# A change to a kernel

A Trainium2 kernel in raw Bass. Each change is traced through the code before it is run; then its result is given, and at the end why.

## The inputs

From the reference program:

~~~python
kernel_name = 'mk_seq_postln_d1_jaxref_r8_d2a42f'
~~~

The reference program's inputs, by name, type and shape:

~~~text
L0_attn_x: float32 [16, 256, 128]
L0_attn_Wq: float32 [128, 128]
L0_attn_Wk: float32 [32, 128]
L0_attn_Wv: float32 [32, 128]
L0_attn_Wg: float32 [32, 128]
L0_attn_Wo: float32 [128, 128]
L0_attn_q_gain: float32 [16]
L0_attn_lambda_param: float32 [16]
L0_ffn_cn_w1: float32 [128, 128]
L0_ffn_cn_b1: float32 [128]
L0_ffn_cn_w2: float32 [128, 64]
L0_ffn_cn_b2: float32 [64]
L0_ffn_cn_w3: float32 [64, 32]
L0_ffn_cn_b3: float32 [32]
L0_ffn_cn_w4: float32 [32, 1]
L0_ffn_cn_b4: float32 [1]
L0_ffn_gc_w1: float32 [128, 64]
L0_ffn_gc_b1: float32 [64]
L0_ffn_gc_w2: float32 [64, 32]
L0_ffn_gc_b2: float32 [32]
L0_ffn_gc_w3: float32 [32, 1]
L0_ffn_gc_b3: float32 [1]
L0_ffn_adaptive_range: float32 [1]
~~~

## The kernel

This version passes the check below. Parts that the changes do not touch are left out, as marked.

~~~python
import concourse.bass as bass
from concourse import mybir
from contextlib import ExitStack
F32 = mybir.dt.float32
BF16 = mybir.dt.bfloat16
I32 = mybir.dt.int32
ALU = mybir.AluOpType
ACT = mybir.ActivationFunctionType
AX = mybir.AxisListType
BATCH, SEQ, DIM = 16, 256, 128
HEADS, G, HD = 16, 4, 8
R = HEADS // G
HALF = HD // 2
T = SEQ // 128
KV = G * HD
QK = DIM + KV
PROJ = DIM + 3 * KV
SLOTS = 8
OUTROW = HALF + 1
PAD = 3 * OUTROW
VWIDTH = PAD + 32
SAFE_GAIN = 8.0
FUTURE = -1e30
CYCLES = 3
TOK = BATCH * SEQ
NEWTON = 2
ROOT_BITS = float(0x5F3759DF)
LN_EPS = 1e-5
TINY = 1e-15
RMS_EPS = 1.1920928955078125e-07
KINDS = [(0, 0), (0, 1), (1, 1)]
DIAGONAL = (0, 2)
PAIRS = G // 2
EDGE = 64
PAST, LATE, EARLY = range(3)
TILES = ([(PAST, s, h) for s in range(2) for h in range(PAIRS)] + [(LATE, s, h) for s in range(2) for h in range(PAIRS)]
         + [(EARLY, None, h) for h in range(PAIRS)])
EARLY_PAD = OUTROW
EARLY_WIDTH = EARLY_PAD + 32
BLOCKS = len(KINDS) * R * 2
def reach(eng, sem, n):
    if not isinstance(n, int) or n > 0:
        eng.wait_ge(sem, n)
def reach_alone(eng, sem, n, zeros_ready):
    eng.wait_ge(zeros_ready, 1)
    reach(eng, sem, n)
def block_kernel(nc, A, out):
    ctx = ExitStack()
    with ctx:
        def sb(name, shape, dt=F32):
            return ctx.enter_context(nc.sbuf_tensor(name, shape, dt))
        def ps(name, shape, dt=F32):
            return ctx.enter_context(nc.psum_tensor(name, shape, dt))
        def sem(name):
            return ctx.enter_context(nc.semaphore(name))
# ... lines 56 to 93 left out
        NQ = T * R * 2 * G
        NK = T * 2 * G
# ... lines 96 to 120 left out
        X0 = sb("X0", [128, TOK])
        xsum = sb("xsum", [128, BATCH])
        X = sb("X", [128, TOK])
        Y = sb("Y", [128, TOK])
        cn_w1 = sb("cn_w1", [128, 128])
# ... lines 126 to 129 left out
        cn_b2 = sb("cn_b2", [128, 1])
# ... lines 131 to 151 left out
        h1 = sb("h1", [128, 4 * 512])
        h2 = sb("h2", [128, 2 * 512])
        h3 = sb("h3", [128, 512])
        coup = sb("coup", [128, 4, 512])
# ... lines 156 to 161 left out
        result = sb("result", [128, 4, 4, DIM])
        S = [ps(f"S{i}", [128, 2, R * 128]) for i in range(2)]
        O = ps("O", [128, R * 128])
        MA = ps("MA", [128, 512])
        MB = ps("MB", [128, 512])
        MC = ps("MC", [128, 512])
        Z_BANKS = (S[0][:, 0, :], S[0][:, 1, :], O[:, :], MC[:, :])
        BACK_BANKS = (S[1][:, 0, :], S[1][:, 1, :], MA[:, :], MB[:, :])
        MB16 = MB[:, :].bitcast(BF16)
        MC16 = MC[:, :].bitcast(BF16)
        names = ("w_proj_loaded trig_gain_loaded ident_future_loaded w_out_loaded ffn_loaded tables_ready zeros_ready biases_halved "
                 "proj_done qkvg_ready gate_ready values_ready early_values_ready "
                 "square_done sum_sq_done sum_eps_done bits_step_done estimate_ready root_step_done rstd_ready turned_done rotated_done roped_done "
                 "part0_done rest1_done part1_done parts_ready gain_step_done bounded_ready "
# ... lines 176 to 178 left out
                 "o_ready o_turned rden_done heads_done heads_turned headsT_ready projected summed_done "
                 "stats_done moments_done var_eps_done ln_rstd_ready x1_ready x1_turned X0_ready xsum_ready "
                 "zeros_done powers_ready w_out_step_done gains_ready g1_done hg1_ready g2_done hg2_ready g3_done tanh_g_ready steady_done ratio_ready first_Y_loaded "
                 "h3_done gelu3_done "
                 "turned_back f_stats_done f_moments_done f_var_done f_rstd_done f_shift_done result_ready").split()
        n_ = {n: sem(n) for n in names}
# ... lines 185 to 187 left out
        exp_done = [sem(f"exp_done_{n}") for n in range(len(TILES))]
        pv_done = [sem(f"pv_done_{m}") for m in range(len(TILES) // 2)]
        h1_done = [sem(f"h1_done{c}") for c in range(2)]
        gelu1_done = [sem(f"gelu1_done{c}") for c in range(2)]
        h2_done = [sem(f"h2_done{c}") for c in range(2)]
        gelu2_done = [sem(f"gelu2_done{c}") for c in range(2)]
        z_done = [sem(f"z_done{j}") for j in range(4)]
        tanh_done = [sem(f"tanh_done{j}") for j in range(4)]
# ... lines 196 to 200 left out
        def batches(eng, step):
            step(0, 0, 0)
            step(1, 1, 0)
            with eng.Fori(1, BATCH // 2 - 1) as i:
                step(eng.snap(i * 2), 0, i)
                step(eng.snap(i * 2 + 1), 1, i)
            step(BATCH - 2, 0, BATCH // 2 - 1)
            step(BATCH - 1, 1, BATCH // 2 - 1)
        def cycles(half_cycle):
            for u in range(2, 2 * CYCLES):
                half_cycle(u, u % 2)
        @block.sync
        def _(sp):
# ... lines 214 to 224 left out
            def load_projected(n, p):
                src = A["xT"][bass.ds(n + 2, 1)].rearrange("o d s -> d (o s)")
                sp.wait_ge(n_["proj_done"], n + 1)
                sp.dma_start(xT_in[p][:, :], src).then_inc(xT_loaded[p], 16)
            def load_residual(n, p):
                res = A["x"][bass.ds(n + 2, 1)].rearrange("o (t p) d -> p (o t) d", p=128)
                sp.wait_ge(n_["summed_done"], n + 1)
                sp.dma_start(x_res[p][:, :, :], res).then_inc(res_loaded[p], 16)
            def swap_halves(src, at, done):
                sp.dma_start(Y[0:64, at], src[64:128, at]).then_inc(done, 16)
                sp.dma_start(Y[64:128, at], src[0:64, at]).then_inc(done, 16)
            def swap_first(start, count):
                at = bass.ds(start, 512)
                to_low, to_high, of_low, of_high = Y[0:64, at], Y[64:128, at], X0[0:64, at], X0[64:128, at]
                sp.wait_ge(n_["X0_ready"], count * 2)
                reach(sp, n_["first_Y_loaded"], (count - 1) * 32)
                sp.dma_start(to_low, of_high).then_inc(n_["first_Y_loaded"], 16)
                sp.dma_start(to_high, of_low).then_inc(n_["first_Y_loaded"], 16)
# ... lines 243 to 280 left out
        def _(pe):
            def project(b, p, half_b):
                reach(pe, n_["qkvg_ready"], b)
                reach(pe, n_["summed_done"], b - 3)
                pe.wait_ge(xT_loaded[p], (half_b + 1) * 16)
                for t in range(T):
                    mm = pe.matmul(MA[:, t * PROJ:(t + 1) * PROJ], xT_in[p][:, t * 128:(t + 1) * 128], w_proj[:, :],
                                   start=True, stop=True)
                mm.then_inc(n_["proj_done"], 1)
            def turn_queries(b, t, parts_in="parts_ready", turned="turned"):
                pe.wait_ge(n_[parts_in], b + 1)
                if t == 1:
                    reach(pe, n_["heads_done"], b - 1)
                bank = (MC16, MB16)[t]
                for n in range(R * 2):
                    u = (t * R * 2 + n) * G
                    mm = pe.transpose(bank[:, n * 128:(n + 1) * 128],
                                      parts[:, u:u + G, :, :].rearrange("p u s d -> p (u s d)"), ident16[:, :])
                mm.then_inc(n_[f"q{t}_{turned}"], 1)
            def turn_keys(b):
                pe.wait_ge(n_["parts_ready"], b + 1)
                pe.wait_ge(n_["q0_ready"], b + 1)
                for n in range(T * 2):
                    u = NQ + n * G
                    mm = pe.transpose(MC16[:, n * 128:(n + 1) * 128],
                                      parts[:, u:u + G, :, :].rearrange("p u s d -> p (u s d)"), ident16[:, :])
                mm.then_inc(n_["k_turned"], 1)
            def group_rows(g):
                return slice(32 * g, 32 * g + 32)
            def blocks_for_maximum(b, p):
# ... lines 311 to 313 left out
                for k, (kt, qt) in enumerate(KINDS):
                    for n in range(R * 2):
# ... lines 316 to 319 left out
                        for g in range(G):
# ... lines 321 to 326 left out
                            if k in DIAGONAL:
                                mm = pe.matmul(cols, ident16[:, :], future16[:, qt, :], start=False, stop=True)
                            mm.then_inc(n_["block_part_done" if g < G - 1 else "block_scored"], 1)
                for t in range(T):
                    turn_queries(b, t, "max_parts_ready", "turned_max")
            def halves(t):
                return slice(EDGE * t, EDGE * t + EDGE)
            def one_edge(rows, n):
                return ident16[rows, rows].rearrange("p (o n) -> p o n", o=1).broadcast_to([EDGE, n, EDGE])
            def past_scores(p, bank, s, h):
                for j in range(2):
                    rows = group_rows(2 * h + j)
                    q = qT[p][rows, 1, :, s, :].rearrange("p r (e n) -> p r e n", e=2)[:, :, ::-1, :]
                    mm = pe.matmul(bank[:, j, :], kT[p][rows, 0, s, :], q, start=True, stop=True)
                return mm
            def late_scores(p, bank, s, h):
                def part(t, keys, masked):
                    for j in range(2):
                        rows = group_rows(2 * h + j)
                        mm = pe.matmul(bank[halves(keys), j, t * 256:(t + 1) * 256], kT[p][rows, t, s, halves(keys)],
                                       qT[p][rows, t, :, s, halves(1 - t)], start=True, stop=not masked)
                    return mm
# ... lines 349 to 371 left out
            def scores(b, p, n, general):
                kind, s, h = TILES[n]
                if n == 0:
                    pe.wait_ge(n_["k_ready"], b + 1)
                    pe.wait_ge(n_["q0_ready_max" if general else "q0_ready"], b + 1)
                    pe.wait_ge(n_["q1_ready_max" if general else "q1_ready"], b + 1)
                if n >= 2:
                    pe.wait_ge(exp_done[n - 2], b + 1)
                else:
                    reach(pe, exp_done[len(TILES) - 2 + n], b)
# ... lines 382 to 389 left out
            def weigh(b, p, m):
                if m == 0:
                    pe.wait_ge(n_["values_ready"], b + 1)
                    reach(pe, n_["o_ready"], b)
                if m == 4:
                    pe.wait_ge(n_["early_values_ready"], b + 1)
                for n in (2 * m, 2 * m + 1):
                    pe.wait_ge(exp_done[n], b + 1)
                s = m % 2
                if m < 2:
                    at = PAD - OUTROW * (2 + s)
                    for g in range(G):
                        mm = pe.matmul(O[32 * g:32 * g + 32, :], values[p][:, 0, g, s, at:at + 32], probs_past[:, s, g, :],
                                       start=m == 0, stop=False)
                elif m < 4:
                    for t in range(T):
                        at = PAD - OUTROW * (2 * t + s)
                        for g in range(G):
                            mm = pe.matmul(O[32 * g:32 * g + 32, :].rearrange("p (r n) -> p r n", r=R)[:, :, EDGE:],
                                           values[p][:, t, g, s, at:at + 32], probs_late[:, s, g, t * 256:(t + 1) * 256],
                                           start=False, stop=False)
                else:
                    for s in range(2):
                        at = EARLY_PAD - OUTROW * s
                        for g in range(G):
                            mm = pe.matmul(O[32 * g:32 * g + 32, :].rearrange("p (r n) -> p r n", r=R)[:, :, 0:EDGE],
                                           early_values[p][:, g, s, at:at + 32], probs_early[:, g, s * 256:(s + 1) * 256],
                                           start=False, stop=s == 1)
                mm.then_inc(pv_done[m], 1)
            def turn_outputs(b):
                pe.wait_ge(n_["o_ready"], b + 1)
                reach(pe, n_["X0_ready"], b)
                for r in range(R):
                    mm = pe.transpose(MB[:, r * 128:(r + 1) * 128], o_sb[:, r * 128:(r + 1) * 128], ident[:, :])
                mm.then_inc(n_["o_turned"], 1)
            def turn_heads(b, projected_more):
                pe.wait_ge(n_["heads_done"], b + 1)
                reach(pe, n_["summed_done"], b)
                if projected_more:
                    pe.wait_ge(n_["qkvg_ready"], b + 4)
                for t in range(T):
                    mm = pe.transpose(MA[:, t * 128:(t + 1) * 128], heads[:, t, :], ident[:, :])
                mm.then_inc(n_["heads_turned"], 1)
            def output_projection(b):
                pe.wait_ge(n_["headsT_ready"], b + 1)
                for t in range(T):
                    mm = pe.matmul(MA[:, t * 128:(t + 1) * 128], headsT[:, t * 128:(t + 1) * 128], w_out[:, :],
                                   start=True, stop=True)
                mm.then_inc(n_["projected"], 1)
            def turn_x1(b, bank=MB):
                pe.wait_ge(n_["x1_ready"], b + 1)
                if bank is not MB:
                    pe.wait_ge(gelu1_done[1], 1)
                for t in range(T):
                    mm = pe.transpose(bank[:, t * 128:(t + 1) * 128], x1[:, t, :], ident[:, :])
                mm.then_inc(n_["x1_turned"], 1)
            def attend(b, p, half_b, general):
                first, second, last = (isinstance(b, int) and b == n for n in (0, 1, BATCH - 1))
                project_more = not last and not (isinstance(b, int) and b == BATCH - 2)
                scores(b, p, 0, general)
                scores(b, p, 1, general)
                if not first:
                    weigh(b - 1, 1 - p, 4)
                scores(b, p, 2, general)
# ... lines 454 to 482 left out
            def attention(general):
                turn_queries(0, 0)
                turn_queries(0, 1)
                turn_keys(0)
                if general:
                    blocks_for_maximum(0, 0)
                pe.wait_ge(n_["w_out_step_done"], 3)
                batches(pe, lambda b, p, half_b: attend(b, p, half_b, general))
# ... lines 491 to 493 left out
            pe.wait_ge(n_["bounded_ready"], 1)
            is_bounded = pe.value_load(bounded[0:1, 0:1], min_val=0, max_val=1)
            with pe.If(is_bounded < 1):
                attention(True)
            with pe.Else():
                attention(False)
            def dense1(u, h, first, c):
                if not first:
                    for j in (2 * c, 2 * c + 1):
                        pe.wait_ge(X_done[j], u - 1)
                if u >= 2 and c == 0:
                    pe.wait_ge(tanh_done[0], u - 1)
                    pe.wait_ge(tanh_done[1], u - 1)
                if u == 1 and c == 0:
                    pe.wait_ge(n_["X0_ready"], 12)
                elif u == 1:
                    pe.wait_ge(n_["X0_ready"], BATCH)
                if u >= 1:
                    pe.wait_ge(gelu1_done[c], u)
                else:
                    pe.wait_ge(exp_done[len(TILES) - 2 + c], BATCH)
                for j in range(2):
                    at = h * 2048 + (2 * c + j) * 512
                    mm = pe.matmul(S[c][:, j, :], cn_w1[:, :], X[:, at:at + 512] if not first else X0[:, at:at + 512],
                                   start=True, stop=True)
                mm.then_inc(h1_done[c], 1)
            def dense2(u, c):
                pe.wait_ge(gelu1_done[c], u + 1)
                bank = MC if u == 0 else MA
                if c == 1:
                    pe.wait_ge(gelu2_done[0], u + 1)
                elif u >= 2:
                    pe.wait_ge(gelu2_done[1], u)
                elif u == 1:
                    pe.wait_ge(n_["summed_done"], BATCH)
                for j in range(2):
                    mm = pe.matmul(bank[64 * j:64 * j + 64, :], cn_w2[:, :], h1[:, (2 * c + j) * 512:(2 * c + j + 1) * 512],
                                   start=True, stop=True)
                mm.then_inc(h2_done[c], 1)
            def dense3(u):
                if u == 1:
                    pe.wait_ge(n_["tanh_g_ready"], 2)
                for c in range(2):
                    pe.wait_ge(gelu2_done[c], u + 1)
                    mm = pe.matmul(MB[64 * c:64 * c + 64, :], cn_w3[:, :], h2[:, c * 512:(c + 1) * 512],
                                   start=True, stop=True)
                mm.then_inc(n_["h3_done"], 1)
            def spread_z(u):
                pe.wait_ge(n_["gelu3_done"], u + 1)
                pe.wait_ge(gelu1_done[0], min(u + 2, 2 * CYCLES))
                if u >= 1:
                    pe.wait_ge(tanh_done[2], u)
                    pe.wait_ge(tanh_done[3], u)
                else:
                    pe.wait_ge(n_["tanh_g_ready"], 1)
                for j in range(4):
                    rows = slice(32 * j, 32 * j + 32)
                    pe.matmul(Z_BANKS[j], cn_w4[rows, :], h3[rows, :], start=True, stop=True).then_inc(z_done[j], 1)
            def global_net(h, layer):
                bank = (O, MB)[h]
                if layer == 1:
                    if h == 1:
                        pe.wait_ge(n_["gelu3_done"], 1)
                    pe.wait_ge(n_["xsum_ready"], 8 * (h + 1))
                    pe.matmul(bank[0:64, 0:8], gc_w1[:, :], xsum[:, 8 * h:8 * h + 8], start=True, stop=True).then_inc(n_["g1_done"], 1)
                elif layer == 2:
                    pe.wait_ge(n_["hg1_ready"], h + 1)
                    pe.matmul(bank[0:32, 0:8], gc_w2[:, :], hg1[:, :], start=True, stop=True).then_inc(n_["g2_done"], 1)
                else:
                    pe.wait_ge(n_["hg2_ready"], h + 1)
                    pe.matmul(bank[:, 0:8], gc_w3[:, :], hg2[:, :], start=True, stop=True).then_inc(n_["g3_done"], 1)
            def half_cycle(u, h):
                dense1(u, h, False, 0)
                dense3(u - 1)
                dense2(u, 0)
                spread_z(u - 1)
                dense1(u, h, False, 1)
                dense2(u, 1)
            def turn_back(f):
                pe.wait_ge(X_done[f % 4], CYCLES * 2 - 1 + f // 4)
                if f >= 4:
                    pe.wait_ge(n_["result_ready"], f - 3)
                elif f < 2:
                    pe.wait_ge(gelu1_done[1], 2 * CYCLES)
                elif f == 2:
                    pe.wait_ge(gelu2_done[1], 2 * CYCLES)
                else:
                    pe.wait_ge(n_["gelu3_done"], 2 * CYCLES)
                bank = BACK_BANKS[f % 4]
                for t in range(4):
                    at = f * 512 + t * 128
                    pe.matmul(bank[:, t * 128:(t + 1) * 128], X0[:, at:at + 128], ident[:, :], start=True, stop=False)
                    mm = pe.matmul(bank[:, t * 128:(t + 1) * 128], X[:, at:at + 128], ident[:, :], start=False, stop=True)
                mm.then_inc(n_["turned_back"], 1)
            last_b = BATCH - 1
            weigh(last_b, last_b % 2, 4)
            turn_x1(last_b - 1)
            pe.wait_ge(n_["ffn_loaded"], 16 * FFN_LOADS)
            dense1(0, 0, True, 0)
            turn_outputs(last_b)
            dense1(0, 0, True, 1)
            turn_heads(last_b, False)
            dense1(1, 1, True, 0)
            output_projection(last_b)
            dense2(0, 0)
            global_net(0, 1)
            dense2(0, 1)
            global_net(0, 2)
            dense3(0)
            turn_x1(last_b, S[1][:, 0, :])
            global_net(0, 3)
            dense2(1, 0)
            spread_z(0)
            dense1(1, 1, True, 1)
            global_net(1, 1)
            dense2(1, 1)
            global_net(1, 2)
            global_net(1, 3)
            cycles(half_cycle)
            dense3(5)
            turn_back(0)
            spread_z(5)
            for f in range(1, 8):
                turn_back(f)
        @block.scalar
        def _(act):
            def copy_projection(b, p):
                act.wait_ge(n_["proj_done"], b + 1)
                reach(act, n_["values_ready"], b - 1)
                act.activation(qkvg[p][:, :, :].rearrange("p t c -> p (t c)"), MA[:, 0:T * PROJ], ACT.Copy)\
                   .then_inc(n_["qkvg_ready"], 1)
            def keep_x1(b, bank=MB):
                at = b * SEQ
                act.wait_ge(n_["x1_turned"], b + 1)
                act.activation(X0[:, bass.ds(at, SEQ)], bank[:, 0:SEQ], ACT.Copy).then_inc(n_["X0_ready"], 1)
            def gate_tanh(b, p):
                act.wait_ge(n_["qkvg_ready"], b + 1)
                act.activation(gate[p][:, :, :], qkvg[p][:, :, QK + KV:PROJ], ACT.Tanh, scale=0.5)\
                   .then_inc(n_["gate_ready"], 1)
            def exponentials(b, n):
                kind, s, h = TILES[n]
                act.wait_ge(scores_done[n], b + 1)
                if n % 2 == 0:
                    reach(act, pv_done[n // 2], b)
                pair = slice(2 * h, 2 * h + 2)
                dst = (probs_early[:, pair, :] if kind == EARLY
                       else (probs_past if kind == PAST else probs_late)[:, s, pair, :])
                act.activation(dst, S[n % 2][:, :, :], ACT.Exp).then_inc(exp_done[n], 1)
            def copy_outputs(b):
                for done in pv_done:
                    act.wait_ge(done, b + 1)
                reach(act, n_["o_turned"], b)
                act.activation(o_sb[:, :], O[:, :], ACT.Copy).then_inc(n_["o_ready"], 1)
            def copy_heads(b):
                act.wait_ge(n_["heads_turned"], b + 1)
                reach(act, n_["projected"], b)
                act.activation(headsT[:, :], MA[:, 0:T * 128], ACT.Copy).then_inc(n_["headsT_ready"], 1)
            def attend(b, p, half_b):
                first, second, last = (isinstance(b, int) and b == n for n in (0, 1, BATCH - 1))
# ... lines 653 to 668 left out
                exponentials(b, 7)
                if not first:
                    copy_heads(b - 1)
                exponentials(b, 8)
# ... lines 673 to 676 left out
            batches(act, attend)
            act.wait_ge(n_["ffn_loaded"], 16 * FFN_LOADS)
            act.mul(cn_b4[:, 1:2], cn_b4[:, 0:1], 0.5)
            act.mul(gc_b3[:, 1:2], gc_b3[:, 0:1], 0.5).then_inc(n_["biases_halved"], 1)
            act.wait_ge(n_["biases_halved"], 1)
            def global_net(h, layer):
                bank = (O, MB)[h]
                act.wait_ge(n_[f"g{layer}_done"], h + 1)
                if layer == 1:
                    act.activation(hg1[:, :], bank[0:64, 0:8], ACT.Gelu, bias=gc_b1[:, :], scale=1.0 / SEQ).then_inc(n_["hg1_ready"], 1)
                elif layer == 2:
                    act.activation(hg2[:, :], bank[0:32, 0:8], ACT.Gelu, bias=gc_b2[:, :]).then_inc(n_["hg2_ready"], 1)
                else:
                    act.activation(tanh_g[:, 8 * h:8 * h + 8], bank[:, 0:8], ACT.Tanh, bias=gc_b3[:, 1:2], scale=0.5)\
                       .then_inc(n_["tanh_g_ready"], 1)
            def gelu1(u, c):
                act.wait_ge(h1_done[c], u + 1)
                if u >= 1:
                    act.wait_ge(h2_done[c], u)
                act.activation(h1[:, c * 1024:(c + 1) * 1024], S[c][:, :, :].rearrange("p s n -> p (s n)"),
                               ACT.Gelu, bias=cn_b1[:, :]).then_inc(gelu1_done[c], 1)
            def coupling_tanh(u, *blocks):
                for j in blocks:
                    act.wait_ge(z_done[j], u + 1)
                    if u >= 1:
                        act.wait_ge(cY_done[j], u)
                    act.activation(coup[:, j, :], Z_BANKS[j], ACT.Tanh, bias=cn_b4[:, 1:2], scale=0.5).then_inc(tanh_done[j], 1)
            def gelu2(u, c):
                act.wait_ge(h2_done[c], u + 1)
                if u >= 1:
                    act.wait_ge(n_["h3_done"], u)
                act.activation(h2[:, c * 512:(c + 1) * 512], (MC if u == 0 else MA)[:, :], ACT.Gelu, bias=cn_b2[:, :])\
                   .then_inc(gelu2_done[c], 1)
            def gelu3(u):
                act.wait_ge(n_["h3_done"], u + 1)
                if u >= 1:
                    for done in z_done:
                        act.wait_ge(done, u)
                act.activation(h3[:, :], MB[:, :], ACT.Gelu, bias=cn_b3[:, :]).then_inc(n_["gelu3_done"], 1)
            def half_cycle(u, h):
                gelu1(u, 0)
                gelu3(u - 1)
                coupling_tanh(u - 1, 0, 1)
                gelu2(u, 0)
                gelu1(u, 1)
                coupling_tanh(u - 1, 2, 3)
                gelu2(u, 1)
            def store_normalized(f):
                act.wait_ge(n_["f_shift_done"], f + 1)
                if f >= 4:
                    act.wait_ge(stored[f % 4], 16)
                bank = BACK_BANKS[f % 4]
                for t in range(4):
                    a = act.activation(result[:, f % 4, t, :], bank[:, t * 128:(t + 1) * 128], ACT.Identity,
                                       bias=f_shift[:, f, t:t + 1], scale=f_rstd[:, f, t:t + 1])
                a.then_inc(n_["result_ready"], 1)
            copy_outputs(BATCH - 1)
            keep_x1(BATCH - 2)
            gelu1(0, 0)
            gelu1(0, 1)
            copy_heads(BATCH - 1)
            gelu2(0, 0)
            gelu1(1, 0)
            global_net(0, 1)
            gelu2(0, 1)
            global_net(0, 2)
            gelu3(0)
            keep_x1(BATCH - 1, S[1][:, 0, :])
            global_net(0, 3)
            coupling_tanh(0, 0, 1)
            gelu2(1, 0)
            gelu1(1, 1)
            coupling_tanh(0, 2)
            global_net(1, 1)
            coupling_tanh(0, 3)
            gelu2(1, 1)
            global_net(1, 2)
            global_net(1, 3)
            cycles(half_cycle)
            gelu3(5)
            coupling_tanh(5, 0, 1, 2, 3)
            for f in range(8):
                store_normalized(f)
        @block.vector
        def _(dve):
            dve.memset(ln_eps[:, :], LN_EPS)
            dve.memset(one_half[:, :], 1.5)
            for t in range(T):
                for rows in range(T):
                    dve.memset(own_half[EDGE * rows:EDGE * rows + EDGE, t, :, :], 1.0 if rows == t else 0.0)
            dve.memset(minus_half[:, :], -0.5).then_inc(n_["powers_ready"], 1)
            dve.wait_ge(n_["zeros_done"], 1)
# ... lines 769 to 773 left out
            SCALE, ROOT = HALF ** -0.5 * HD ** 0.5, HD ** 0.5
# ... lines 775 to 813 left out
            def normalize_queries(b):
                dve.wait_ge(n_["rotated_done"], b + 1)
                dve.wait_ge(n_["rstd_ready"], b + 1)
                for t in range(T):
                    for lo, hi, at, n in ((0, HEADS, t * R * 2 * G, R * 2), (HEADS, HEADS + G, NQ + t * 2 * G, 2)):
                        last = dve.tensor_tensor(
                            roped[:, at:at + n * G, :].rearrange("p (n g) d -> p g n d", g=G),
                            rotated[:, t, lo * HD:hi * HD].rearrange("p (g n d) -> p g n d", g=G, d=HALF),
                            rstd[:, t, lo:hi, :].rearrange("p h s -> p (h s)").rearrange("p (g n o) -> p g n o", g=G, o=1)
                            .broadcast_to([128, G, n, HALF]), ALU.mult)
                last.then_inc(n_["roped_done"], 1)
            def split(b):
                def slots(lo, n, a, b_, src):
                    dst = parts[:, a:b_, lo:lo + n, :]
                    src = src[:, a:b_, :].rearrange("p u (o d) -> p u o d", o=1)
                    return dst, (src.broadcast_to([128, b_ - a, n, HALF]) if n > 1 else src)
                N = NQ + NK
# ... lines 831 to 845 left out
            def gate_values(b, p):
                dve.wait_ge(n_["gate_ready"], b + 1)
                dve.scalar_tensor_tensor(out=values[p][:, :, :, :, PAD:PAD + HALF].rearrange("p t g s d -> p t (g s) d"),
                                         in0=gate[p][:, :, :].rearrange("p t (n d) -> p t n d", d=HALF), scalar=1.0,
                                         in1=qkvg[p][:, :, QK:QK + KV].rearrange("p t (n d) -> p t n d", d=HALF),
                                         op0=ALU.add, op1=ALU.mult)\
                   .then_inc(n_["values_ready"], 1)
            def copy_queries(b, p, t, suffix=""):
                dve.wait_ge(n_[f"q{t}_turned{suffix}"], b + 1)
                dve.tensor_copy(qT[p][:, t, :, :, :].rearrange("p r s n -> p (r s n)"), (MC16, MB16)[t][:, :])\
                   .then_inc(n_[f"q{t}_ready{suffix}"], 1)
            def copy_keys(b, p):
                dve.wait_ge(n_["k_turned"], b + 1)
                dve.tensor_copy(kT[p][:, :, :, :].rearrange("p t s n -> p (t s n)"), MC16[:, 0:T * 2 * 128])\
                   .then_inc(n_["k_ready"], 1)
# ... lines 861 to 885 left out
            def normalize_heads(b):
                turned_o = MB[:, :].rearrange("p (n c) -> p n c", c=32)[:, :, 0:4 * OUTROW]\
                    .rearrange("p n (w c) -> p n w c", c=OUTROW)
                dve.wait_ge(n_["o_turned"], b + 1)
                dve.reciprocal(rden[:, :, :], turned_o[:, :, :, HALF]).then_inc(n_["rden_done"], 1)
                dve.wait_ge(n_["rden_done"], b + 1)
                for t in range(T):
                    last = dve.tensor_tensor(
                        heads[:, t, :].rearrange("p (n s d) -> p n s d", s=2, d=HALF),
                        turned_o[:, :, 2 * t:2 * t + 2, 0:HALF],
                        rden[:, :, 2 * t:2 * t + 2].rearrange("p n (s o) -> p n s o", o=1).broadcast_to([128, R * G, 2, HALF]),
                        ALU.mult)
                last.then_inc(n_["heads_done"], 1)
            def add_residual(b, p, half_b):
                dve.wait_ge(n_["projected"], b + 1)
                dve.wait_ge(res_loaded[p], (half_b + 1) * 16)
                dve.tensor_tensor(summed[:, :, :].rearrange("p t d -> p (t d)"), MA[:, 0:T * 128],
                                  x_res[p][:, :, :].rearrange("p t d -> p (t d)"), ALU.add).then_inc(n_["summed_done"], 1)
                dve.wait_ge(n_["summed_done"], b + 1)
                for t in range(T):
                    last = dve.bn_stats(stats[:, t, :], summed[:, t, :])
                last.then_inc(n_["stats_done"], 1)
                reach_alone(dve, n_["stats_done"], b + 1, n_["zeros_ready"])
                for t in range(T):
                    last = dve.bn_aggr(moments[:, t, :], stats[:, t, :])
                last.then_inc(n_["moments_done"], 1)
            def normalize(b):
                dve.wait_ge(n_["ln_rstd_ready"], b + 1)
                reach(dve, n_["x1_turned"], b)
                for t in range(T):
                    last = dve.tensor_scalar(x1[:, t, :], summed[:, t, :], moments[:, t, 0:1], ln_rstd[:, t:t + 1],
                                             ALU.subtract, ALU.mult)
                last.then_inc(n_["x1_ready"], 1)
            def sum_x1(b):
                at = b * SEQ
                reach_alone(dve, n_["X0_ready"], b + 1, n_["zeros_ready"])
                dve.tensor_reduce(xsum[:, bass.ds(b, 1)], X0[:, bass.ds(at, SEQ)], AX.X, ALU.add).then_inc(n_["xsum_ready"], 1)
            def attend(b, p, half_b, general):
                first, second, last = (isinstance(b, int) and b == n for n in (0, 1, BATCH - 1))
# ... lines 925 to 969 left out
            def attention(general):
                gate_values(0, 0)
                normalize_queries(0)
                split(0)
                rotate(1, 1)
                copy_queries(0, 0, 0)
                copy_queries(0, 0, 1)
                copy_keys(0, 0)
                if general:
                    subtract_maximum(0, 0)
                normalize_queries(1)
                split(1)
                batches(dve, lambda b, p, half_b: attend(b, p, half_b, general))
# ... lines 983 to 985 left out
            with dve.Else():
                attention(False)
            def coupling_gains():
                dve.wait_ge(n_["ffn_loaded"], 16 * FFN_LOADS)
                dve.tensor_scalar(global_gain[:, :], arange_in[:, :], 0.7, None, ALU.mult)
                dve.tensor_scalar(gain_raw[:, :], arange_in[:, :], 0.3, None, ALU.mult).then_inc(n_["gains_ready"], 1)
                dve.wait_ge(n_["gains_ready"], 1)
                dve.tensor_scalar(gain_tiny[:, :], gain_raw[:, :], gain_raw[:, :], TINY * TINY, ALU.mult, ALU.is_lt).then_inc(n_["gains_ready"], 1)
                dve.wait_ge(n_["gains_ready"], 2)
                dve.scalar_tensor_tensor(out=gain_kept[:, :], in0=gain_tiny[:, :], scalar=2 * TINY, in1=gain_raw[:, :],
                                         op0=ALU.mult, op1=ALU.add).then_inc(n_["gains_ready"], 1)
                dve.wait_ge(n_["gains_ready"], 3)
                dve.tensor_tensor(local_gain[:, :], gain_kept[:, :], turn_sign[:, :], ALU.mult)
                dve.reciprocal(gain_inverse[:, :], gain_kept[:, :]).then_inc(n_["gains_ready"], 1)
            def steady_ratio(h):
                at = slice(8 * h, 8 * h + 8)
                dve.wait_ge(n_["gains_ready"], 4)
                dve.wait_ge(n_["tanh_g_ready"], h + 1)
                dve.tensor_scalar(steady[:, at], tanh_g[:, at], global_gain[:, :], 0.1, ALU.mult, ALU.add).then_inc(n_["steady_done"], 1)
                dve.wait_ge(n_["steady_done"], h + 1)
                dve.tensor_scalar(ratio[:, at], steady[:, at], gain_inverse[:, :], None, ALU.mult).then_inc(n_["ratio_ready"], 1)
            def add_turned(u, h, j):
                at = h * 2048 + j * 512
                old = X0 if u < 2 else X
                dve.wait_ge(n_["ratio_ready"], h + 1)
                dve.wait_ge(tanh_done[j], u + 1)
                if u < 2:
                    dve.wait_ge(n_["first_Y_loaded"], 32 * (4 * h + j + 1))
# ... lines 1014 to 1024 left out
            def half_cycle(u, h):
                for j in range(4):
                    add_turned(u, h, j)
                    if u == 5:
                        shift_of(j)
                        stats_of(j + 1)
                if u == 4:
                    stats_of(0)
            def stats_of(f):
                dve.wait_ge(n_["turned_back"], f + 1)
                bank = BACK_BANKS[f % 4]
                for t in range(4):
                    last = dve.bn_stats(f_stats[:, f, t, :], bank[:, t * 128:(t + 1) * 128])
                last.then_inc(n_["f_stats_done"], 1)
                dve.wait_ge(n_["f_stats_done"], f + 1)
                for t in range(4):
                    last = dve.bn_aggr(f_mom[:, f, t, :], f_stats[:, f, t, :])
                last.then_inc(n_["f_moments_done"], 1)
            def shift_of(f):
                dve.wait_ge(n_["f_rstd_done"], f + 1)
                dve.scalar_tensor_tensor(out=f_shift[:, f, :], in0=f_mom[:, f, :, 0], scalar=-1.0, in1=f_rstd[:, f, :],
                                         op0=ALU.mult, op1=ALU.mult).then_inc(n_["f_shift_done"], 1)
            last_b = BATCH - 1
            normalize(last_b - 1)
            coupling_gains()
            normalize_heads(last_b)
            sum_x1(last_b - 1)
            add_residual(last_b, 1, BATCH // 2 - 1)
            normalize(last_b)
            sum_x1(last_b)
            steady_ratio(0)
            half_cycle(0, 0)
# ... lines 1057 to 1074 left out
            def root(count, mean, eps, shifted, sem_in, sem_mid, out_, sem_out):
                n = shifted.shape[-1]
                pool.wait_ge(sem_in, count)
                pool.tensor_tensor(shifted, mean, eps[:, 0:n], ALU.add).then_inc(sem_mid, 1)
                pool.wait_ge(sem_mid, count)
                pool.tensor_tensor(out_, shifted, minus_half[:, 0:n], ALU.pow).then_inc(sem_out, 1)
# ... lines 1081 to 1102 left out
            def early_copy(b, p):
                pool.wait_ge(n_["values_ready"], b + 1)
                reach(pool, pv_done[4], b - 1)
                for t in range(T):
                    at = EARLY_PAD + 2 * OUTROW * t
                    last = pool.tensor_tensor(early_values[p][:, :, :, at:at + HALF].rearrange("p g s d -> p (g s) d"),
                                              values[p][:, t, :, :, PAD:PAD + HALF].rearrange("p g s d -> p (g s) d"),
                                              own_half[:, t, :, :], ALU.mult)
                last.then_inc(n_["early_values_ready"], 1)
            def attend(b, p, half_b):
                first, last = (isinstance(b, int) and b == n for n in (0, BATCH - 1))
                refine_more = not last and not (isinstance(b, int) and b == BATCH - 2)
                if refine_more:
                    refine(b + 3)
                if not last:
                    early_copy(b + 1, 1 - p)
                if not first:
                    root(b, moments[:, :, 1], ln_eps, var_eps[:, :], n_["moments_done"], n_["var_eps_done"],
                         ln_rstd[:, :], n_["ln_rstd_ready"])
# ... lines 1122 to 1134 left out
FFN_LOADS = 17
ORDER = list(range(128)) + list(range(192, 256)) + list(range(128, 192))
# ... lines 1137 to 1152 left out
def kernel(**inputs):
# ... lines 1154 to 1156 left out
    I = {k.replace("L0_attn_", "").replace("L0_ffn_", ""): np.asarray(v) for k, v in inputs.items()}
    x = I["x"]
    woT = np.transpose(I["Wo"]).reshape(G, R, 2, HALF, DIM).transpose(1, 0, 2, 3, 4)
    def by_head(a):
        return np.broadcast_to(a.reshape(G, R).T[:, :, None, None], (R, G, 2, HALF)).reshape(128, 1)
    def both(half):
        return np.broadcast_to(woT[:, :, half:half + 1], (R, G, 2, HALF, DIM)).reshape(128, DIM)
    col = lambda a, n: np.tile(a.reshape(-1, 1), (n, 1))
    arrays = dict(
# ... lines 1166 to 1169 left out
        cn_w1=I["cn_w1"], cn_w2=I["cn_w2"], cn_w3=I["cn_w3"], cn_w4=np.broadcast_to(np.tile(I["cn_w4"].reshape(32, 1), (4, 1)), (128, 128)),
# ... lines 1171 to 1176 left out
    aps = {k: nc.dram_tensor(f"in_{k}", v.shape, mybir.dt.from_np(v.dtype), kind="ExternalInput").ap()
           for k, v in arrays.items()}
    out = nc.dram_tensor("out", (TOK, DIM), F32, kind="ExternalOutput").ap()
# ... lines 1180 to 1183 left out
~~~

## The check

Each version is built for the chip and then run in the instruction-level simulator with its race detector on. The run must end, and the outputs must be finite and agree with the reference within bounds. A version can fail by a data race, a semaphore race, a deadlock, NaN or inf, wrong values, a read of memory that it has not written, or a refusal by the build. The simulator fills memory that was never written with NaN and refuses most reads of bytes that still belong to an earlier tile.

## Change 1, to the kernel above

~~~diff
--- before.py
+++ after.py
@@ -165,8 +165,10 @@
         MA = ps("MA", [128, 512])
         MB = ps("MB", [128, 512])
         MC = ps("MC", [128, 512])
-        Z_BANKS = (S[0][:, 0, :], S[0][:, 1, :], O[:, :], MC[:, :])
-        BACK_BANKS = (S[1][:, 0, :], S[1][:, 1, :], MA[:, :], MB[:, :])
+        Z_BANKS = (O[:, :], MC[:, :], O[:, :], MC[:, :])
+        BACK_BANKS = (S[0][:, 0, :], S[0][:, 1, :], S[1][:, 0, :], S[1][:, 1, :])
+        GLOBAL_BANKS = (O, S[0][:, 0, :])
+        H2_BANKS = ((MC, MB), (MA, MB))
         MB16 = MB[:, :].bitcast(BF16)
         MC16 = MC[:, :].bitcast(BF16)
         names = ("w_proj_loaded trig_gain_loaded ident_future_loaded w_out_loaded ffn_loaded tables_ready zeros_ready biases_halved "
@@ -418,7 +420,7 @@
                 mm.then_inc(pv_done[m], 1)
             def turn_outputs(b):
                 pe.wait_ge(n_["o_ready"], b + 1)
-                reach(pe, n_["X0_ready"], b)
+                reach(pe, n_["X0_ready"], b if not isinstance(b, int) or b < BATCH - 1 else b - 1)
                 for r in range(R):
                     mm = pe.transpose(MB[:, r * 128:(r + 1) * 128], o_sb[:, r * 128:(r + 1) * 128], ident[:, :])
                 mm.then_inc(n_["o_turned"], 1)
@@ -438,8 +440,6 @@
                 mm.then_inc(n_["projected"], 1)
             def turn_x1(b, bank=MB):
                 pe.wait_ge(n_["x1_ready"], b + 1)
-                if bank is not MB:
-                    pe.wait_ge(gelu1_done[1], 1)
                 for t in range(T):
                     mm = pe.transpose(bank[:, t * 128:(t + 1) * 128], x1[:, t, :], ident[:, :])
                 mm.then_inc(n_["x1_turned"], 1)
@@ -497,63 +497,65 @@
                 attention(True)
             with pe.Else():
                 attention(False)
-            def dense1(u, h, first, c):
-                if not first:
-                    for j in (2 * c, 2 * c + 1):
+            def dense1(u, h, first, *blocks):
+                for j in blocks:
+                    c = j // 2
+                    if j % 2 == 0:
+                        if u >= 1:
+                            pe.wait_ge(gelu1_done[c], u)
+                        else:
+                            pe.wait_ge(exp_done[len(TILES) - 2 + c], BATCH)
+                    if not first:
                         pe.wait_ge(X_done[j], u - 1)
-                if u >= 2 and c == 0:
-                    pe.wait_ge(tanh_done[0], u - 1)
-                    pe.wait_ge(tanh_done[1], u - 1)
-                if u == 1 and c == 0:
-                    pe.wait_ge(n_["X0_ready"], 12)
-                elif u == 1:
-                    pe.wait_ge(n_["X0_ready"], BATCH)
-                if u >= 1:
-                    pe.wait_ge(gelu1_done[c], u)
-                else:
-                    pe.wait_ge(exp_done[len(TILES) - 2 + c], BATCH)
-                for j in range(2):
-                    at = h * 2048 + (2 * c + j) * 512
-                    mm = pe.matmul(S[c][:, j, :], cn_w1[:, :], X[:, at:at + 512] if not first else X0[:, at:at + 512],
+                    elif u == 1:
+                        pe.wait_ge(n_["X0_ready"], 8 + 2 * j + 2 if j < 2 else BATCH)
+                    if u == 1 and j == 2:
+                        pe.wait_ge(n_["X0_ready"], BATCH)
+                    if u == 2 and j == 0:
+                        pe.wait_ge(n_["tanh_g_ready"], 2)
+                    at = h * 2048 + j * 512
+                    mm = pe.matmul(S[c][:, j % 2, :], cn_w1[:, :], X[:, at:at + 512] if not first else X0[:, at:at + 512],
                                    start=True, stop=True)
-                mm.then_inc(h1_done[c], 1)
+                    if j % 2 == 1:
+                        mm.then_inc(h1_done[c], 1)
             def dense2(u, c):
                 pe.wait_ge(gelu1_done[c], u + 1)
-                bank = MC if u == 0 else MA
+                bank = H2_BANKS[min(u, 1)][c]
                 if c == 1:
-                    pe.wait_ge(gelu2_done[0], u + 1)
+                    reach(pe, n_["gelu3_done"], u)
                 elif u >= 2:
-                    pe.wait_ge(gelu2_done[1], u)
+                    pe.wait_ge(gelu2_done[0], u)
                 elif u == 1:
                     pe.wait_ge(n_["summed_done"], BATCH)
+                else:
+                    pe.wait_ge(n_["X0_ready"], BATCH - 1)
                 for j in range(2):
                     mm = pe.matmul(bank[64 * j:64 * j + 64, :], cn_w2[:, :], h1[:, (2 * c + j) * 512:(2 * c + j + 1) * 512],
                                    start=True, stop=True)
                 mm.then_inc(h2_done[c], 1)
             def dense3(u):
-                if u == 1:
-                    pe.wait_ge(n_["tanh_g_ready"], 2)
                 for c in range(2):
                     pe.wait_ge(gelu2_done[c], u + 1)
                     mm = pe.matmul(MB[64 * c:64 * c + 64, :], cn_w3[:, :], h2[:, c * 512:(c + 1) * 512],
                                    start=True, stop=True)
                 mm.then_inc(n_["h3_done"], 1)
-            def spread_z(u):
-                pe.wait_ge(n_["gelu3_done"], u + 1)
-                pe.wait_ge(gelu1_done[0], min(u + 2, 2 * CYCLES))
-                if u >= 1:
-                    pe.wait_ge(tanh_done[2], u)
-                    pe.wait_ge(tanh_done[3], u)
-                else:
-                    pe.wait_ge(n_["tanh_g_ready"], 1)
-                for j in range(4):
+            def spread_z(u, *blocks):
+                for j in blocks:
+                    if j == 0:
+                        pe.wait_ge(n_["gelu3_done"], u + 1)
+                        if u == 0:
+                            pe.wait_ge(n_["tanh_g_ready"], 1)
+                    if j >= 2:
+                        pe.wait_ge(tanh_done[j - 2], u + 1)
+                    elif u >= 1:
+                        pe.wait_ge(tanh_done[j + 2], u)
                     rows = slice(32 * j, 32 * j + 32)
                     pe.matmul(Z_BANKS[j], cn_w4[rows, :], h3[rows, :], start=True, stop=True).then_inc(z_done[j], 1)
             def global_net(h, layer):
-                bank = (O, MB)[h]
+                bank = GLOBAL_BANKS[h]
                 if layer == 1:
                     if h == 1:
-                        pe.wait_ge(n_["gelu3_done"], 1)
+                        pe.wait_ge(gelu1_done[0], 2)
                     pe.wait_ge(n_["xsum_ready"], 8 * (h + 1))
                     pe.matmul(bank[0:64, 0:8], gc_w1[:, :], xsum[:, 8 * h:8 * h + 8], start=True, stop=True).then_inc(n_["g1_done"], 1)
                 elif layer == 2:
@@ -565,20 +567,18 @@
             def half_cycle(u, h):
                 dense1(u, h, False, 0)
                 dense3(u - 1)
+                dense1(u, h, False, 1)
+                spread_z(u - 1, 0, 1)
+                dense1(u, h, False, 2, 3)
+                spread_z(u - 1, 2, 3)
                 dense2(u, 0)
-                spread_z(u - 1)
-                dense1(u, h, False, 1)
                 dense2(u, 1)
             def turn_back(f):
                 pe.wait_ge(X_done[f % 4], CYCLES * 2 - 1 + f // 4)
                 if f >= 4:
                     pe.wait_ge(n_["result_ready"], f - 3)
-                elif f < 2:
-                    pe.wait_ge(gelu1_done[1], 2 * CYCLES)
-                elif f == 2:
-                    pe.wait_ge(gelu2_done[1], 2 * CYCLES)
                 else:
-                    pe.wait_ge(n_["gelu3_done"], 2 * CYCLES)
+                    pe.wait_ge(gelu1_done[f // 2], 2 * CYCLES)
                 bank = BACK_BANKS[f % 4]
                 for t in range(4):
                     at = f * 512 + t * 128
@@ -587,33 +587,36 @@
                 mm.then_inc(n_["turned_back"], 1)
             last_b = BATCH - 1
             weigh(last_b, last_b % 2, 4)
-            turn_x1(last_b - 1)
             pe.wait_ge(n_["ffn_loaded"], 16 * FFN_LOADS)
-            dense1(0, 0, True, 0)
+            dense1(0, 0, True, 0, 1)
             turn_outputs(last_b)
-            dense1(0, 0, True, 1)
+            turn_x1(last_b - 1, MC)
+            dense1(0, 0, True, 2, 3)
             turn_heads(last_b, False)
-            dense1(1, 1, True, 0)
+            dense1(1, 1, True, 0, 1)
             output_projection(last_b)
             dense2(0, 0)
+            dense2(0, 1)
             global_net(0, 1)
-            dense2(0, 1)
+            turn_x1(last_b, S[1][:, 0, :])
             global_net(0, 2)
             dense3(0)
-            turn_x1(last_b, S[1][:, 0, :])
             global_net(0, 3)
+            spread_z(0, 0, 1)
+            dense1(1, 1, True, 2, 3)
+            global_net(1, 1)
+            spread_z(0, 2, 3)
+            global_net(1, 2)
             dense2(1, 0)
-            spread_z(0)
-            dense1(1, 1, True, 1)
-            global_net(1, 1)
+            global_net(1, 3)
             dense2(1, 1)
-            global_net(1, 2)
-            global_net(1, 3)
             cycles(half_cycle)
             dense3(5)
             turn_back(0)
-            spread_z(5)
-            for f in range(1, 8):
+            spread_z(5, 0, 1)
+            turn_back(1)
+            spread_z(5, 2, 3)
+            for f in range(2, 8):
                 turn_back(f)
         @block.scalar
         def _(act):
@@ -680,7 +683,7 @@
             act.mul(gc_b3[:, 1:2], gc_b3[:, 0:1], 0.5).then_inc(n_["biases_halved"], 1)
             act.wait_ge(n_["biases_halved"], 1)
             def global_net(h, layer):
-                bank = (O, MB)[h]
+                bank = GLOBAL_BANKS[h]
                 act.wait_ge(n_[f"g{layer}_done"], h + 1)
                 if layer == 1:
                     act.activation(hg1[:, :], bank[0:64, 0:8], ACT.Gelu, bias=gc_b1[:, :], scale=1.0 / SEQ).then_inc(n_["hg1_ready"], 1)
@@ -705,7 +708,7 @@
                 act.wait_ge(h2_done[c], u + 1)
                 if u >= 1:
                     act.wait_ge(n_["h3_done"], u)
-                act.activation(h2[:, c * 512:(c + 1) * 512], (MC if u == 0 else MA)[:, :], ACT.Gelu, bias=cn_b2[:, :])\
+                act.activation(h2[:, c * 512:(c + 1) * 512], H2_BANKS[min(u, 1)][c][:, :], ACT.Gelu, bias=cn_b2[:, :])\
                    .then_inc(gelu2_done[c], 1)
             def gelu3(u):
                 act.wait_ge(n_["h3_done"], u + 1)
@@ -714,12 +717,13 @@
                         act.wait_ge(done, u)
                 act.activation(h3[:, :], MB[:, :], ACT.Gelu, bias=cn_b3[:, :]).then_inc(n_["gelu3_done"], 1)
             def half_cycle(u, h):
+                gelu3(u - 1)
                 gelu1(u, 0)
-                gelu3(u - 1)
                 coupling_tanh(u - 1, 0, 1)
+                gelu1(u, 1)
+                coupling_tanh(u - 1, 2)
                 gelu2(u, 0)
-                gelu1(u, 1)
-                coupling_tanh(u - 1, 2, 3)
+                coupling_tanh(u - 1, 3)
                 gelu2(u, 1)
             def store_normalized(f):
                 act.wait_ge(n_["f_shift_done"], f + 1)
@@ -731,27 +735,27 @@
                                        bias=f_shift[:, f, t:t + 1], scale=f_rstd[:, f, t:t + 1])
                 a.then_inc(n_["result_ready"], 1)
             copy_outputs(BATCH - 1)
-            keep_x1(BATCH - 2)
             gelu1(0, 0)
+            keep_x1(BATCH - 2, MC)
             gelu1(0, 1)
             copy_heads(BATCH - 1)
+            gelu1(1, 0)
             gelu2(0, 0)
-            gelu1(1, 0)
+            gelu2(0, 1)
             global_net(0, 1)
-            gelu2(0, 1)
+            keep_x1(BATCH - 1, S[1][:, 0, :])
             global_net(0, 2)
             gelu3(0)
-            keep_x1(BATCH - 1, S[1][:, 0, :])
             global_net(0, 3)
             coupling_tanh(0, 0, 1)
+            gelu1(1, 1)
+            global_net(1, 1)
+            coupling_tanh(0, 2)
+            global_net(1, 2)
             gelu2(1, 0)
-            gelu1(1, 1)
-            coupling_tanh(0, 2)
-            global_net(1, 1)
             coupling_tanh(0, 3)
+            global_net(1, 3)
             gelu2(1, 1)
-            global_net(1, 2)
-            global_net(1, 3)
             cycles(half_cycle)
             gelu3(5)
             coupling_tanh(5, 0, 1, 2, 3)
@@ -1045,8 +1049,8 @@
                 dve.scalar_tensor_tensor(out=f_shift[:, f, :], in0=f_mom[:, f, :, 0], scalar=-1.0, in1=f_rstd[:, f, :],
                                          op0=ALU.mult, op1=ALU.mult).then_inc(n_["f_shift_done"], 1)
             last_b = BATCH - 1
+            coupling_gains()
             normalize(last_b - 1)
-            coupling_gains()
             normalize_heads(last_b)
             sum_x1(last_b - 1)
             add_residual(last_b, 1, BATCH // 2 - 1)
~~~

### Trace

1. Hunks in order.
- Bank maps: Z on O and MC twice each; BACK on the four S banks; GLOBAL_BANKS is O and S[0] half 0; H2_BANKS is (MC, MB) for u=0 and (MA, MB) later.
- `turn_outputs`: the X0_ready count for b=15 falls from 15 to 14.
- `turn_x1`: the gelu1_done[1] wait is removed.
- `dense1`: takes blocks j, with X_done, X0_ready and tanh_g_ready waits per block.
- `dense2`: bank by c; waits on gelu3_done, gelu2_done[0], summed_done or X0_ready 15.
- `dense3`: the tanh_g_ready wait is removed.
- `spread_z`: takes blocks, with tanh_done waits per pair.
- `global_net` (PE, ACT): new bank; h=1 waits gelu1_done[0] ≥ 2.
- PE `half_cycle` and tail are reordered, and `turn_back` has other waits. ACT `half_cycle` and tail are reordered, and `gelu2` reads `H2_BANKS[min(u, 1)][c]`. On DVE, `coupling_gains` moves before `normalize(14)`.

2. `turn_outputs(15)` writes MB. MB last held turned outputs of batch 14, read by `normalize_heads(14)`. The batch 14 call of `turn_heads` waits heads_done 15, but its place inside `attend` is left out. Batch 14's x1 now goes to MC, so count 15 is no longer needed, and count 14 covers `keep_x1(13)`. `turn_x1(14, MC)` overwrites MC16, whose reads ended at k_ready 16 and q0_ready 16 (q0_ready_max 16 when `general`), waited in `scores` with n == 0. The printed lines show no conflict here.

3. Can the tail lock up at its start? PE: dense1(0; 0,1), turn_outputs(15), turn_x1(14, MC), dense1(0; 2,3), turn_heads, dense1(1; 0,1), output_projection. ACT: copy_outputs(15), gelu1(0,0), keep_x1(14), gelu1(0,1), copy_heads, gelu1(1,0). DVE: coupling_gains, normalize(14), normalize_heads(15), sum_x1(14), add_residual(15). x1_ready 15 needs only ln_rstd_ready 15, x1_turned 14 and the FFN loads. h1_done[1]=1 follows turn_x1(14). gelu1(1,0) needs h1_done[0]=2 and h2_done[0]=1; the latter comes from dense2(0,0), which waits X0_ready 15, already produced by keep_x1(14). No cycle.

4. u=1 X0 reads: j=0 reads X0 columns 2048 to 2559, batches 8 and 9, and waits 8+0+2=10. j=1 waits 12. j=2,3 wait 16. The conditional groups as `(8 + 2*j + 2) if j < 2 else BATCH`. h1_done[c] rises once per pair, at j=1 and j=3, so the ACT counts stay u+1.

5. dense2(0,0) writes MC after X0_ready 15, so keep_x1(14) has read it. dense2(0,1) writes MB with no wait of its own, since `reach(..., 0)` emits none; turn_heads(15) already waited heads_done 16, after DVE's last MB read. turn_x1(15) into S[1] lost its wait on gelu1_done[1] ≥ 1, yet `pe.wait_ge(gelu1_done[c], u + 1)` in dense2(0,1) precedes it on PE.

6. Does dense3(0) overwrite MB before gelu2(0,1) has read it? Its c=0 trip waits only gelu2_done[0] ≥ 1, then writes MB[0:64]. PE has first passed global_net(0,2), which waits hg1_ready 1. ACT raises that in global_net(0,1), issued after gelu2(0,1), and ScalarE is strict FIFO by the Trainium skill (TensorE page). For u=0 this is ordered by that neighbour, not by dense3 itself.

7. The same question for u=1. dense2(1,1) uses `H2_BANKS[min(u, 1)][c]` = MB and fills partitions 0 to 127. `gelu2(1,1)` reads `H2_BANKS[...][c][:, :]` = MB[:, :] and signals gelu2_done[1]=2. After dense2(1,1), PE goes to half_cycle(2,0): dense1(2,0,False,0), then dense3(1).
dense1 block 0 waits gelu1_done[0] ≥ 2, X_done[0] ≥ 1 and tanh_g_ready ≥ 2. ACT's order here is gelu2(1,0), coupling_tanh(0,3), global_net(1,3), gelu2(1,1). All the ACT events behind those waits precede gelu2(1,1). X_done[0] ≥ 1 is the first update of block 0, fed by tanh_done[0] ≥ 1; part of `add_turned` is left out, but a first count cannot rest on gelu2(1,1) from its printed waits.
dense3(1), c=0: `pe.wait_ge(gelu2_done[c], u + 1)` is gelu2_done[0] ≥ 2, from gelu2(1,0). Then the matmul writes MB[0:64]. The wait on gelu2_done[1] comes only on the c=1 trip, after that write has been issued.

8. Could another signal carry the order? After gelu2(1,1) ACT's next instruction is gelu3(1), which needs h3_done 2 from dense3(1). So the only increment that shows gelu2(1,1) finished is gelu2_done[1]=2, and PE has not waited on it. The write to MB partitions 0 to 63 and ScalarE's read of the same bytes are therefore unordered. Previously gelu2(u,1) read MC or MA, so the late c=1 wait was enough. The Trainium skill's PSUM page also calls a TensorE write beside a ScalarE access on one bank and quadrant a collision.

9. Middle and last trips: half_cycle(4) runs dense3(3) after dense1 block 0 (gelu1_done[0] ≥ 4, X_done[0] ≥ 3), and ACT has coupling_tanh(2,3) and gelu2(3,1) behind gelu2(3,0). The hole is the same. The closing dense3(5) follows dense2(5,1) directly with only gelu2_done[0] ≥ 6 at c=0, and is open too.

10. Remaining places. spread_z(0,0,1) writes O after tanh_g_ready 1 and MC after gelu2_done[0]. Blocks 2 and 3 wait tanh_done[0], tanh_done[1] ≥ u+1, and the next u waits tanh_done[2], tanh_done[3]. global_net(1,1) writes S[0] after gelu1_done[0] ≥ 2, and dense1(2, block 0) waits tanh_g_ready 2 before reuse. dense2(u,1) waits gelu3_done u, the reader of MB. dense2(u,0) on MA waits gelu2_done[0] ≥ u. turn_back(f<4) waits gelu1_done[f//2] ≥ 6, and later f wait result_ready. These close.

11. Deadlock in the steady part: ACT's gelu3(1) needs dense3(1); gelu1(2,0) needs dense1 blocks 0 and 1, both ahead of spread_z(1,0,1); coupling_tanh(1,0) and (1,1) feed spread_z(1,2,3); gelu2(2,0) follows tanh 2, and dense2(2,0) follows spread_z(1,2,3). No cycle, so the run should reach step 7's pair.

12. Weighing: the only fault found is the missing order between gelu2(u,1)'s read of MB and the c=0 matmul of dense3(u), for u from 1. It is absent from the semaphore graph whatever the timing. Wrong values could also follow, but the race detector should speak first. The forecast is a data race on MB.

Verdict before the run: it fails with a data race (chance of passing: 5 in 100).

### Result

The version failed with a data race.

~~~text
PsumBankConflict: PSUM bank conflict (core 0): PE WRITE(MB) and the earlier Activation READ(MB) both use PSUM bank 6, partitions 0-31, and nothing orders them: the earlier instruction is Activation instruction #261 and engine PE is only synchronized with Activation instructions through #260.
Prior Instruction I-5100 : ACT Activation wait:S[h3_done]>=1 out=[dt.float32@h2_set+512:[[1024, 128], [1, 512]]] in=[dt.float32@MB_set:[[512, 128], [1, 512]], dt.float32@cn_b2_set:[[1, 128], [1, 1]], 1, 0] func=ActivationFunctionType.Gelu  update:S[gelu2_done1]++1
Current Instruction I-4564 :  PE Matmult wait:S[gelu2_done0]>=2 out=[dt.float32@MB_set:[[512, 64], [1, 512]]] in=[dt.float32@h2_set:[[1024, 128], [1, 512]], dt.float32@cn_w3_set:[[64, 128], [1, 64]]] start_tensor_calc=True stop_tensor_calc=True tile_size=(128, 64) tile_position=(0, 0) 
~~~

## Trying a fix

Steps 7 and 8 found this: ACT #261 is `gelu2(1,1)` reading MB and raising gelu2_done1; the PE write is the c=0 matmul of `dense3(1)`, waiting only gelu2_done0 ≥ 2. That reaches #260, `gelu2(1,0)`. A gelu2_done[1] wait before the loop also closes step 9's later trips.

~~~diff
--- before.py
+++ after.py
@@ -535,4 +535,5 @@
                 mm.then_inc(h2_done[c], 1)
             def dense3(u):
+                pe.wait_ge(gelu2_done[1], u + 1)
                 for c in range(2):
                     pe.wait_ge(gelu2_done[c], u + 1)
~~~

Every dense3 now waits for gelu2(u,1)'s read of MB before its first write. The c=1 trip already required the same count, and no instruction between the two waits feeds ACT, since h3_done rises only after both matmuls; no new cycle or count arises. For u=5, dense2(5,1) is already issued. The remaining risk is a second fault in the reordered tail or its left-out neighbours; the other bank handovers recount cleanly, so passing is likely. Chance of passing: 88 in 100.

The patched version passed the check.

The run confirms that the patch cures the race at u=1; the patched version was not run on a chip. One reading in the try is false: "That reaches #260, `gelu2(1,0)`". `global_net(1,3)` directly precedes `gelu2(1,1)` on ACT, and PE knows of it through tanh_g_ready ≥ 2. For u=0 the wait repeats an order held by hg1_ready; for later u it gives up only the faulty overlap on MB.

## Why change 1 failed

The Trainium skill's PSUM page gives the rule: accesses of two engines to one bank and quadrant must be ordered. It measured a TensorE write against a ScalarE read raising `PSUM_COLLISION`, with wrong data read, so on a chip an overlap of the two would raise that error and can give `gelu2` wrong data (this kernel on a chip: not run). Before the change, `gelu2` read MC or MA and never MB, so the late wait was enough.

The trace in hindsight. The forecast was right, and by the real cause. Steps 7 and 8 decided it and hold, and step 6 correctly cleared u=0 through `hg1_ready`. Step 5 is wrong that dense2(0,1) has no wait of its own: it waits for gelu1_done[1] ≥ 1, as the same step says later, and lacks only a wait for MB. Step 10's gelu2_done[0] ≥ u for dense2(u,0) holds from u=2; at u=1 the printed wait is summed_done ≥ 16, which follows `add_residual(15)`'s read of MA.

Step 2 leaned on the left-out order inside `attend`, and step 7 on the partly left-out `add_turned` behind X_done. The patched version keeps the rest of the change and passes, which supports the closings in steps 2 to 5, 10 and 11. Step 9's later trips have the same hole by the code, though the failing run stopped at u=1.

To carry over. When an intermediate result is moved into a PSUM bank that a later loop writes, check that each earlier access by another engine to a bank and quadrant that the loop writes is ordered before the first write there, by a wait at that place or by another signal, and not only before the trip that uses its data.
